# A change to a kernel

A Trainium2 kernel in raw Bass. Each change is traced through the code before it is run; then its result is given, and at the end why.

## The inputs

From the reference program:

~~~python
kernel_name = 'mk_perceiver_d1_seqx_r2_9a9e29'
~~~

The reference program's inputs, by name, type and shape:

~~~text
x: float32 [16, 64, 512]
ctx_1024: float32 [16, 1601, 512]
L0_xattn_Wq: float32 [512, 512]
L0_xattn_bq: float32 [512]
L0_xattn_Wk: float32 [512, 512]
L0_xattn_bk: float32 [512]
L0_xattn_Wv: float32 [512, 512]
L0_xattn_bv: float32 [512]
L0_attn_c_attn_w: float32 [1536, 512]
L0_attn_c_attn_b: float32 [1536]
L0_attn_q2l_w: float32 [32, 32]
L0_attn_q2l_b: float32 [32]
L0_attn_kv2l_w: float32 [32, 32]
L0_attn_kv2l_b: float32 [32]
L0_attn_l2o_w: float32 [32, 32]
L0_attn_l2o_b: float32 [32]
L0_attn_wqk_w: float32 [32, 32]
L0_attn_wqk_b: float32 [32]
L0_attn_cproj_w: float32 [512, 512]
L0_attn_cproj_b: float32 [512]
L0_ffn_W1: float32 [2048, 512]
L0_ffn_b1: float32 [2048]
L0_ffn_W2: float32 [512, 2048]
L0_ffn_b2: float32 [512]
~~~

## The kernel

This version passes the check below. Parts that the changes do not touch are left out, as marked.

~~~python
from contextlib import ExitStack
import numpy as np
from concourse import mybir
ALU = mybir.AluOpType
ACT = mybir.ActivationFunctionType
F32 = mybir.dt.float32
BF16 = mybir.dt.bfloat16
F8 = mybir.dt.float8e4
AX_X = mybir.AxisListType.X
P = 128
B, T, D = 16, 64, 512
S = 1601
PAIR = 2
NP = B // PAIR
KC = D // P
H, HD = 16, 32
GH = P // HD
F = 4 * D
FT = S // P
REM = S - FT * P
NT = FT + 1
KEYS = (401, 400, 400, 400)
KOFF = (0, 401, 801, 1201)
NG = len(KEYS)
KSLOTS, VSLOTS = 4, 6
LAG = 2
XSCALE = float(D) ** -0.5
ASCALE = float(HD) ** -0.5
EPS = 1e-5
QB = 127.0
ROUND = 12582912.0
NEG = -1e30
ROWS = {"lat": (0, 2 * HD), "bv": (64, D), "cpb": (64 + D, D), "b2": (64 + 2 * D, D), "b1": (64 + 3 * D, F)}
NCOLS = 3 * KC + 2 * KC + 2
def rows_of(t):
    return P if t < FT else REM
def build(nc, x, keys_in, vals_in, fold_in, wv_in, cp_in, ca_in, w1_in, w2_in, bd_in, wqk_in, cols_dram, rows_dram,
# ... lines 38 to 40 left out
    with ExitStack() as stack:
        def sb(name, shape, dt=F32):
            return stack.enter_context(nc.sbuf_tensor(name, shape, dt))
        signals = {}
        def sem(name):
            if name not in signals:
                signals[name] = stack.enter_context(nc.semaphore(name))
            return signals[name]
# ... lines 49 to 58 left out
        k_bd = sb("k_bd", [P, KC, GH, P])
# ... lines 60 to 70 left out
        qf_t = sb("qf_t", [P, KC, P])
# ... lines 72 to 78 left out
        mask = sb("mask", [P, T])
# ... lines 80 to 84 left out
        psum = stack.enter_context(nc.psum_tensor("psum", [P, 8, 512], F32))
        banks = [psum[:, n, :] for n in range(8)]
        def flat(t):
            return t[:, :, :].rearrange("p k n -> p (k n)")
        def col(n, w=1):
            return small[:, n:n + w]
        ln_cols = {1: 0, 2: 10, 3: 20}
        c_dot, m_grp, m_row, m_neg, e_bias, e_sum, e_rec = 30, 31, 35, 36, 37, 38, 39
        half, wqkb_col, bqbk, q_bias, prod = 40, 41, 42, 43, 47
# ... lines 94 to 100 left out
        w2_t = w2_raw[:, :].bitcast(F8).rearrange("p (k n) -> p k n", k=F // P)
        x1n = arena_a[:, 0:D]
        q_lat, k_lat, rope_tmp = arena_a[:, 0:D], arena_a[:, D:2 * D], arena_a[:, 2 * D:4 * D]
        att = arena_a[:, 0:H * T].rearrange("p (h k) -> p h k", h=H)
        att_two = arena_a[:, 0:H * T].rearrange("p (m k) -> p m k", k=2 * T)
        att_t = arena_a[:, H * T:2 * H * T].rearrange("p (m q) -> p m q", q=P)
        y_n = scores[:, 0:D]
        y_t = scores[:, D:2 * D].rearrange("p (k q) -> p k q", k=KC)
        ya_t = qf_t
        class Ffn:
            def __init__(self, j):
                base = f_arena[:, :]
                bf = base[:, F:2 * F].bitcast(BF16)
                self.hidden, self.x2n = base[:, 0:F], base[:, 0:D]
                self.hq, self.hq_t = bf[:, 0:F], bf[:, F:2 * F].rearrange("p (k q) -> p k q", q=P)
                self.xq, self.xq_t = bf[:, 0:D], bf[:, D:2 * D].rearrange("p (k q) -> p k q", k=KC)
                self.x2 = x2s[j % 2][:, :]
                self.at = ffn_cols[j % 2]
            def col(self, n, w=1):
                return col(self.at + n, w)
# ... lines 121 to 134 left out
        STAGE_NAMES = ("hid", "bf", "b1", "w2")
        def key_unit(c, h):
            at = (c % 2 * 2 + h) * 4 * KEYS[0]
            return key_ring[:, at:at + 4 * KEYS[c]].rearrange("p (k b s) -> p k b s", k=2, b=PAIR)
        def lat_dst(n):
            return wlat_t[:, n % KC, (n // KC) * D:(n // KC + 1) * D]
        N_LAT, N_OUT = 3 * KC, KC
        BOUT = N_LAT + N_OUT
        def unit_bank(u):
            return banks[2 + u % 6]
        def wait_unit(eng, u):
            if u < BOUT and u % 2 == 0:
                eng.wait_ge(sem("unit_act"), u // 2 + 1)
            else:
                eng.wait_ge(sem("unit_dve"), u // 2 + 1)
        def copy_keys(eng, g):
            r = slice(g * HD, (g + 1) * HD)
            to, at = k_bd[r, :, g, :], banks[6][r, :].rearrange("p (k q) -> p k q", k=KC)
            return eng.activation(to, at, ACT.Copy) if eng is nc.scalar else eng.tensor_copy(to, at)
        def copy_probs(eng, n):
            t0, t1 = 4 * n, min(4 * n + 4, NT)
            r = rows_of(t1 - 1)
            to = p_t[0:r, t0:t1, :].rearrange("p j q -> p (j q)")
            at = banks[2 + n][0:r, 0:(t1 - t0) * P]
            return eng.activation(to, at, ACT.Copy) if eng is nc.scalar else eng.tensor_copy(to, at)
        def q_rt(k):
            return xn_t if k == NP - 1 else x1n_t
        def stages_of(i):
            k = i - 1 if 1 <= i <= NP else None
            j = i - LAG if i >= LAG else None
            return k, j
        block = stack.enter_context(nc.Block())
        @block.sync
        def _(sp):
            def load_keys(i, c):
                for h in range(2):
                    if c >= 2:
                        sp.wait_ge(sem("s_half"), 8 * i + 2 * (c - 2) + h + 1)
                    elif i > 0:
                        sp.wait_ge(sem("s_half"), 8 * (i - 1) + 2 * (c + 2) + h + 1)
                    at = 8 * KOFF[c] + h * 4 * KEYS[c]
                    slot = c % 2 * 2 + h
                    to = key_ring[:, slot * 4 * KEYS[0]:slot * 4 * KEYS[0] + 4 * KEYS[c]]
                    sp.dma_start(to, keys_in[i, :, at:at + 4 * KEYS[c]]).then_inc(sem(f"keys_in{slot}"), 16)
            def load_vals(i, first, end):
                for t in range(first, end):
                    n = NT * i + t
                    if n >= VSLOTS:
                        sp.wait_ge(sem("pv"), n - VSLOTS + 1)
                    r = rows_of(t)
                    to = val_ring[0:r, n % VSLOTS, :, :].rearrange("p b d -> p (b d)")
                    sp.dma_start(to, vals_in[i, t, 0:r, :]).then_inc(sem(f"vals_in{n % VSLOTS}"), 16)
            def load_x(i):
                if i > 0:
                    sp.wait_ge(sem("xn"), i)
                    sp.wait_ge(sem("xb"), i)
                sp.dma_start(x_in[:, :], x_pairs[i]).then_inc(sem("x_in"), 16)
            def load_weight(src, n, stage):
                sp.dma_start(stages[stage], src[n]).then_inc(sem(f"stage_{STAGE_NAMES[stage]}"), 16)
# ... lines 194 to 208 left out
            sp.wait_ge(sem("unit"), KC)
# ... lines 210 to 253 left out
        def _(pool):
            nc.gpsimd.memset(ones[:, :], 1.0).then_inc(sem("ones"), 1)
            nc.gpsimd.memset(col(half), -0.5).then_inc(sem("half"), 1)
            nc.gpsimd.memset(col(round_col), ROUND).then_inc(sem("round"), 1)
            pool.wait_ge(sem("half"), 1)
            def rsqrt(n, value):
                pool.wait_ge(sem(f"ln{n}_var"), value)
                nc.gpsimd.tensor_tensor(col(ln_cols[n] + 9), col(ln_cols[n] + 8), col(half), ALU.pow).then_inc(sem(f"ln{n}_rstd"), 1)
            def add_bv(i):
                if i > 0:
                    pool.wait_ge(sem("x1"), i)
                pool.wait_ge(sem("x_in"), 16 * (i + 1))
                nc.gpsimd.tensor_tensor(xb[:, :], x_in[:, :], bv_row[:, :], ALU.add).then_inc(sem("xb"), 1)
            def add_b2(j):
                pool.wait_ge(sem("x2n"), j + 1)
                nc.gpsimd.tensor_tensor(x2s[j % 2][:, :], x2s[j % 2][:, :], b2_row[:, :], ALU.add).then_inc(sem("x2b"), 1)
            def add_bout(k):
                pool.wait_ge(sem("x1"), k + 1)
                if k >= 2:
                    pool.wait_ge(sem(f"stored{k % 2}"), 16 * (k // 2))
                elif k == 1:
                    pool.wait_ge(sem("tern_moved"), 1)
                else:
                    pool.wait_ge(sem("unit_dve"), BOUT // 2 + 1)
                    pool.wait_ge(sem("blat_out"), 3)
                nc.gpsimd.tensor_tensor(x2s[k % 2][:, :], x1[:, :], bout_row[:, :], ALU.add).then_inc(sem("x1b"), 1)
            rsqrt(1, 1)
            pool.wait_ge(sem("rows_in"), 16 * 3)
            add_bv(0)
            pool.wait_ge(sem("unit"), 2 * KC)
            nc.gpsimd.memset(k_bd[:, :, :, :], 0.0).then_inc(sem("k_zero"), 1)
            pool.wait_ge(sem("unit"), BOUT)
            nc.gpsimd.memset(v_bd[:, :, :, :, :], 0.0).then_inc(sem("v_zero"), 1)
            rsqrt(1, 2)
            for i in range(1, NP + 1):
                k, j = stages_of(i)
                rsqrt(2, k + 1)
# ... lines 291 to 298 left out
                if i == 1:
                    pool.wait_ge(sem("tern"), 5)
                    to = w2_raw[:, :].bitcast(F8)[:, 3 * F:4 * F].bitcast(F32)
                    nc.gpsimd.tensor_copy(to, x2s[1][:, :]).then_inc(sem("tern_moved"), 1)
            rsqrt(3, NP)
            add_b2(NP - 1)
        @block.tensor
        def _(pe):
            def transposes(bank, src, n):
                for m in range(n):
                    mm = nc.tensor.transpose(bank[:, m * P:(m + 1) * P], src(m), ident[:, :])
                return mm
            def product(bank, lhs, rhs, k=KC):
                for n in range(k):
                    mm = nc.tensor.matmul(bank, lhs(n), rhs(n), start=(n == 0), stop=(n == k - 1))
                return mm
            def keep_warm(n, at):
                for _ in range(n):
                    nc.tensor.matmul(at, ident[:, :], ident[:, :], start=True, stop=True)
            def query(i, bank):
                pe.wait_ge(sem("xnt_out"), i + 1)
                for m in range(KC):
                    mm = product(bank[:, m * P:(m + 1) * P], lambda k: wqk_fold[:, k, m * P:(m + 1) * P], lambda k: xn_t[:, k, :])
                mm.then_inc(sem("q"), 1)
            def turn_x(i, bank):
                pe.wait_ge(sem("xn"), i + 1)
                transposes(bank, lambda m: xn[:, m * P:(m + 1) * P], KC).then_inc(sem("xnt"), 1)
            def score(i, c):
# ... lines 327 to 332 left out
                elif c >= 2:
                    pe.wait_ge(sem("s_out"), 4 * i + c - 1)
                bank = banks[c % 2]
                for h in range(2):
# ... lines 337 to 341 left out
                    mm.then_inc(sem("s_half"), 1)
            def values(i, first, end):
                for t in range(first, end):
                    n = NT * i + t
                    pe.wait_ge(sem(f"vals_in{n % VSLOTS}"), 16 * (n // VSLOTS + 1))
                    if t % 4 == 0:
                        q = t // 4
                        pe.wait_ge(sem("pt_dve" if q % 2 else "pt_act"), 2 * i + q // 2 + 1)
                    r = rows_of(t)
                    for b in range(PAIR):
                        mm = nc.tensor.matmul(banks[0][b * T:(b + 1) * T, :], p_t[0:r, t, b * T:(b + 1) * T],
                                              val_ring[0:r, n % VSLOTS, b, :], start=(t == 0), stop=(t == NT - 1))
                    mm.then_inc(sem("pv"), 1)
            def probs(i, n):
                for t in range(4 * n, min(4 * n + 4, NT)):
                    r = rows_of(t)
                    mm = nc.tensor.transpose(banks[2 + n][0:r, (t % 4) * P:(t % 4 + 1) * P], scores[:, t * P:t * P + r], ident[:, :])
                mm.then_inc(sem("pt"), 1)
            def turn_y(i):
                pe.wait_ge(sem("yn"), i + 1)
                pe.wait_ge(sem("pt_act"), 2 * i + 2)
                transposes(banks[4], lambda m: y_n[:, m * P:(m + 1) * P], KC).then_inc(sem("yt"), 1)
            def project(i):
                pe.wait_ge(sem("yt_out"), i + 1)
                pe.wait_ge(sem("s_out"), 4 * i + 4)
                if i == 0:
                    pe.wait_ge(sem("wv_in"), 16)
                product(banks[1], lambda k: y_t[:, k, :], lambda k: wv_t[:, k, :]).then_inc(sem("wv"), 1)
            def f_turn(j, bank):
                f = Ffn(j)
                pe.wait_ge(sem("xq"), j + 1)
                to = bank.bitcast(BF16)
                for k in range(KC):
                    mm = nc.tensor.transpose(to[:, k * P:(k + 1) * P], f.xq[:, k * P:(k + 1) * P], ident_b[:, :])
                mm.then_inc(sem("f_xqt"), 1)
            def f_hidden(j, n):
                f = Ffn(j)
                if j == 0:
                    pe.wait_ge(sem("tern"), 4)
                pe.wait_ge(sem("xqt_out"), j + 1)
                product(banks[2 + n], lambda k: f.xq_t[:, k, :], lambda k: w1_t[:, k, n * D:(n + 1) * D]).then_inc(sem("f_h"), 1)
            def f_turn_hidden(j, n, bank):
                f = Ffn(j)
                pe.wait_ge(sem("hq"), 2 * j + n + 1)
                to = bank.bitcast(BF16)
                for k in range(8):
                    at = (8 * n + k) * P
                    mm = nc.tensor.transpose(to[:, k * P:(k + 1) * P], f.hq[:, at:at + P], ident_b[:, :])
                mm.then_inc(sem("f_hqt"), 1)
            def f_out_last(j, bank):
                f = Ffn(j)
                for k in range(F // P):
                    if k % 8 == 0:
                        pe.wait_ge(sem(f"hqt{k // 8}_out"), j + 1)
                    mm = nc.tensor.matmul(bank, f.hq_t[:, k, :], w2_t[:, k, :], start=(k == 0), stop=(k == F // P - 1))
                mm.then_inc(sem("f_o"), 1)
            def f_out(j, bank):
                f = Ffn(j)
                if j == 0:
                    pe.wait_ge(sem("tern"), 8)
                    pe.wait_ge(sem("tern_moved"), 1)
                pe.wait_ge(sem("hqt0_out"), j + 1)
                pe.wait_ge(sem("hqt1_out"), j + 1)
                product(bank, lambda k: f.hq_t[:, k, :], lambda k: w2_t[:, k, :], F // P).then_inc(sem("f_o"), 1)
            def a_turn_x(k):
                pe.wait_ge(sem("x1n"), k + 1)
                transposes(banks[7], lambda m: x1n[:, m * P:(m + 1) * P], KC).then_inc(sem("a_xt"), 1)
            def a_latent(k, r, bank):
                pe.wait_ge(sem("xt_out"), k + 1)
                product(bank, lambda m: x1n_t[:, m, :], lambda m: wlat_t[:, m, r * D:(r + 1) * D]).then_inc(sem("a_k" if r else "a_q"), 1)
            def a_values(k, bank):
                pe.wait_ge(sem("xt_out"), k + 1)
                for b in range(PAIR):
                    for m in range(KC):
                        w = wlat_t[:, m, 2 * D:3 * D].rearrange("p (m e l) -> p m e l", e=2, l=HD)
                        for e in range(2):
                            to = bank[e * T:(e + 1) * T, b * D // 2:(b + 1) * D // 2].rearrange("p (m l) -> p m l", l=HD)
                            mm = nc.tensor.matmul(to, x1n_t[:, m, b * T:(b + 1) * T], w[:, :, e, :], start=(m == 0), stop=(m == KC - 1))
                mm.then_inc(sem("a_v"), 1)
            def a_turn(k, name, src, bank):
                pe.wait_ge(sem("rope_q" if name == "a_qt" else "rope_k"), k + 1)
                transposes(bank, lambda m: src[:, m * P:(m + 1) * P], KC).then_inc(sem(name), 1)
            def a_query(k, bank):
                pe.wait_ge(sem("qt_out"), k + 1)
                if k == 0:
                    pe.wait_ge(sem("wqk_in"), 16)
                for m in range(KC):
                    mm = nc.tensor.matmul(bank[:, m * P:(m + 1) * P], wqk_bd[:, :], q_rt(k)[:, m, :], start=True, stop=True)
                mm.then_inc(sem("a_qf"), 1)
            def a_scores(k, n, bank):
                pe.wait_ge(sem("qf_out"), k + 1)
                pe.wait_ge(sem("kt0_out"), k + 1)
                pe.wait_ge(sem("kt1_out"), k + 1)
                w = GH * T
                for m in (2 * n, 2 * n + 1):
                    for b in range(PAIR):
                        at = bank[b * T:(b + 1) * T, m % 2 * w:(m % 2 + 1) * w].rearrange("p (g k) -> p g k", g=GH)
                        mm = nc.tensor.matmul(at, qf_t[:, m, b * T:(b + 1) * T], k_bd[:, m, :, b * T:(b + 1) * T], start=True, stop=True)
                mm.then_inc(sem("a_s"), 1)
            def a_probs(k, n, bank):
                pe.wait_ge(sem("norm"), k + 1 + (n if k == NP - 1 else 0))
                transposes(bank, lambda m: att_two[:, 4 * n + m, :], KC).then_inc(sem("a_pt"), 1)
            def a_mix(k):
                pe.wait_ge(sem("apt0_out"), k + 1)
                pe.wait_ge(sem("apt1_out"), k + 1)
# ... lines 447 to 454 left out
            def a_out(k, bank):
                pe.wait_ge(sem("ya_out"), k + 1)
                product(bank, lambda m: ya_t[:, m, :], lambda m: wout_t[:, m, :]).then_inc(sem("a_o"), 1)
            def lat_units(first, end):
                for u in range(first, end):
                    r, m = divmod(u, KC)
                    if m == 0:
                        pe.wait_ge(sem(f"ca_in{r}"), 16)
                    if u >= 6:
                        wait_unit(pe, u - 6)
                    for c in range(KC):
                        mm = nc.tensor.matmul(unit_bank(u)[:, c * P:(c + 1) * P], ca_raw[r][:, c, m * P:(m + 1) * P],
                                              bd_raw[:, min(r, 1), :], start=True, stop=True)
                    mm.then_inc(sem("unit"), 1)
            def out_units():
                pe.wait_ge(sem("cp_in"), 16)
                for n in range(N_OUT):
                    u = N_LAT + n
                    wait_unit(pe, u - 6)
                    nc.tensor.matmul(unit_bank(u), bd_raw[:, 2, :], cp_t[:, n, :], start=True, stop=True).then_inc(sem("unit"), 1)
                wait_unit(pe, BOUT - 6)
                pe.wait_ge(sem("cp_acc"), 1)
                nc.tensor.matmul(unit_bank(BOUT), l2ob_wide, cp_acc, start=True, stop=True).then_inc(sem("unit"), 1)
            def weight_mean(n, bank):
                pe.wait_ge(sem("abs_sum"), 4 + 8 * n)
                pe.wait_ge(sem("abs_dve"), 1)
                nc.tensor.matmul(bank[:, 0:8], ones[:, :], col(abs_sum + 8 * n, 8), start=True, stop=True).then_inc(sem("w_sum"), 1)
# ... lines 482 to 508 left out
            for i in range(NP):
# ... lines 510 to 516 left out
                    pe.wait_ge(sem("s_out"), 2)
# ... lines 518 to 572 left out
                if k is not None:
                    pe.wait_ge(sem("qt_out"), k + 1)
                else:
                    wait_unit(pe, N_LAT + 3)
                probs(i, 3)
                if k is not None:
                    pe.wait_ge(sem("kt0_out"), k + 1)
                    pe.wait_ge(sem("kt1_out"), k + 1)
                    a_query(k, banks[6])
                values(i, 0, 2)
                if k is not None:
                    pe.wait_ge(sem("v_out"), k + 1)
                    a_scores(k, 0, banks[7])
                    a_scores(k, 1, banks[6])
                values(i, 2, 5)
                if j is not None:
                    pe.wait_ge(sem("pt_dve"), 2 * i + 2)
                    f_out(j, banks[5])
                if i == 1:
                    pe.wait_ge(sem("pt_dve"), 2 * i + 2)
# ... lines 593 to 597 left out
                if k is not None:
                    pe.wait_ge(sem("as_out"), 2 * k + 2)
                    a_probs(k, 0, banks[7])
                    a_probs(k, 1, banks[6])
# ... lines 602 to 631 left out
            pe.wait_ge(sem("x1"), NP)
            a_query(k, banks[1])
            pe.wait_ge(sem("res"), ja)
            f_hidden(ja, 0)
            f_hidden(ja, 1)
            pe.wait_ge(sem("k_out"), k + 1)
            a_scores(k, 0, banks[7])
            a_scores(k, 1, banks[6])
            f_hidden(ja, 2)
            f_hidden(ja, 3)
            a_values(k, banks[0])
            pe.wait_ge(sem("as_out"), 2 * k + 1)
            a_probs(k, 0, banks[7])
            pe.wait_ge(sem("as_out"), 2 * k + 2)
            a_probs(k, 1, banks[6])
            pe.wait_ge(sem("xqt_out"), ja + 1)
            pe.wait_ge(sem("fh_out"), 4 * ja + 1)
            a_mix(k)
            a_out(k, banks[1])
            pe.wait_ge(sem("apt1_out"), k + 1)
# ... lines 652 to 671 left out
        def _(act):
            def load(dst, src, signal):
                act.dma_start(dst, src).then_inc(sem(signal), 16)
            def row(name):
                at, w = ROWS[name]
                return rows_dram[:, at:at + w].to_broadcast([P, w])
            def copy(to, at):
                return nc.scalar.activation(to, at, ACT.Copy)
            load(col(raw_cols, NCOLS), cols_dram, "cols_in")
# ... lines 681 to 692 left out
            def turn_x_out(i, bank):
                act.wait_ge(sem("xnt"), i + 1)
                copy(flat(xn_t), bank).then_inc(sem("xnt_out"), 1)
            def unit_out(u):
                act.wait_ge(sem("unit"), u + 1)
                copy(lat_dst(u) if u < N_LAT else wout_t[:, u - N_LAT, :], unit_bank(u)).then_inc(sem("unit_act"), 1)
            def abs_part(n, which, part, stage, loads):
                act.wait_ge(sem(f"stage_{STAGE_NAMES[stage]}"), 16 * loads)
                at = 2 * which + part
                if 4 * n + at:
                    act.wait_ge(sem("abs_sum"), 4 * n + at)
                src = stages[stage][:, part * F // 2:(part + 1) * F // 2]
                nc.scalar.activation(abs_junk, src, ACT.Abs, accum_out=col(abs_sum + 8 * n + at)).then_inc(sem("abs_sum"), 1)
            def gelu(j):
                f = Ffn(j)
                for n in range(4):
                    act.wait_ge(sem("fh_out"), 4 * j + n + 1)
                    part = f.hidden[:, n * D:(n + 1) * D]
                    nc.scalar.activation(part, part, ACT.Gelu).then_inc(sem("gelu"), 1)
            def hq_out(j, n, bank):
                act.wait_ge(sem("f_hqt"), 2 * j + n + 1)
                copy(Ffn(j).hq_t[:, 8 * n:8 * n + 8, :].rearrange("p k q -> p (k q)"), bank.bitcast(BF16)).then_inc(sem(f"hqt{n}_out"), 1)
            def xt_out(k):
                act.wait_ge(sem("a_xt"), k + 1)
                copy(flat(x1n_t), banks[7]).then_inc(sem("xt_out"), 1)
            def qt_out(k, bank):
                act.wait_ge(sem("a_qt"), k + 1)
                copy(flat(q_rt(k)), bank).then_inc(sem("qt_out"), 1)
            def qf_out(k, bank):
                act.wait_ge(sem("a_qf"), k + 1)
                nc.scalar.activation(flat(qf_t), bank, ACT.Identity, bias=col(wqkb_col)).then_inc(sem("qf_out"), 1)
            def att_exp(k):
                for h in range(H):
                    if h == 0:
                        act.wait_ge(sem("a_max"), k + 1)
                    done = nc.scalar.activation(att[:, h, :], att[:, h, :], ACT.Exp, bias=col(a_neg + h), accum_out=col(a_sum + h))
                done.then_inc(sem("a_exp"), 1)
            def att_exp_half(k, n):
                act.wait_ge(sem("a_max"), k + n + 1)
                for h in range(8 * n, 8 * n + 8):
                    done = nc.scalar.activation(att[:, h, :], att[:, h, :], ACT.Exp, bias=col(a_neg + h), accum_out=col(a_sum + h))
                done.then_inc(sem("a_exp"), 1)
            def att_out(k, bank):
                act.wait_ge(sem("a_pt"), 2 * k + 1)
                copy(att_t[:, 0:4, :].rearrange("p m q -> p (m q)"), bank).then_inc(sem("apt0_out"), 1)
            def mix_out(k):
                act.wait_ge(sem("a_y"), k + 1)
                copy(flat(ya_t), banks[2]).then_inc(sem("ya_out"), 1)
            def probs_out(i, n):
                act.wait_ge(sem("pt"), 4 * i + n + 1)
                copy_probs(nc.scalar, n).then_inc(sem("pt_act"), 1)
            turn_x_out(0, banks[7])
            for i in range(NP):
# ... lines 746 to 758 left out
                if i == 1:
                    abs_part(1, 0, 0, 3, 2)
                    abs_part(1, 0, 1, 3, 2)
                act.wait_ge(sem("c_bias"), i + 1)
                nc.scalar.activation(scores[:, :], scores[:, :], ACT.Exp, bias=col(e_bias), scale=XSCALE,
                                     accum_out=col(e_sum)).then_inc(sem("exp"), 1)
                if k is not None:
                    qt_out(k, banks[5])
                    act.wait_ge(sem("a_kt"), k + 1)
                    act.wait_ge(sem("k_zero"), 1)
                    for g in range(2):
                        done = copy_keys(nc.scalar, g)
                    done.then_inc(sem("kt0_out"), 1)
                probs_out(i, 0)
                if k is not None:
                    qf_out(k, banks[6])
                probs_out(i, 2)
                if i == 1:
                    for which, stage in ((1, 2), (2, 0), (3, 1)):
# ... lines 778 to 783 left out
                if k is not None:
                    att_out(k, banks[7])
                act.wait_ge(sem("yt"), i + 1)
                copy(y_t.rearrange("p k q -> p (k q)"), banks[4]).then_inc(sem("yt_out"), 1)
                if k is not None:
                    mix_out(k)
            def hidden_scaled(j, parts):
                f = Ffn(j)
                act.wait_ge(sem("round"), 1)
                act.wait_ge(sem("h_rs"), j - NP + 3)
                for n in parts:
                    part = f.hidden[:, n * F // 2:(n + 1) * F // 2]
                    nc.scalar.activation(part, part, ACT.Identity, bias=col(round_col), scale=f.col(h_rs)).then_inc(sem("h_scaled"), 1)
            def gelu_part(j, n):
                f = Ffn(j)
                act.wait_ge(sem("fh_out"), 4 * j + n + 1)
                part = f.hidden[:, n * D:(n + 1) * D]
                nc.scalar.activation(part, part, ACT.Gelu).then_inc(sem("gelu"), 1)
            k, ja, jb = NP - 1, NP - 2, NP - 1
            xt_out(k)
            qt_out(k, banks[0])
            act.wait_ge(sem("a_kt"), k + 1)
            for g in range(2):
                done = copy_keys(nc.scalar, g)
            done.then_inc(sem("kt0_out"), 1)
            qf_out(k, banks[1])
            att_exp_half(k, 0)
            att_exp_half(k, 1)
            att_out(k, banks[7])
            gelu_part(ja, 0)
            gelu_part(ja, 1)
# ... lines 815 to 819 left out
            hq_out(ja, 1, banks[4])
            act.wait_ge(sem("f_xqt"), jb + 1)
            copy(flat(Ffn(jb).xq_t), banks[2].bitcast(BF16)[:, 0:D]).then_inc(sem("xqt_out"), 1)
            gelu(jb)
            hidden_scaled(jb, (1,))
            hq_out(jb, 0, banks[7])
        @block.vector
        def _(dve):
            vec = nc.vector
            steps = iter(range(1, 10000))
            def step(done):
                done.then_inc(sem("dve_step"), 1)
                dve.wait_ge(sem("dve_step"), next(steps))
            def over_rows(ap, n):
                return ap.unsqueeze(2).to_broadcast([P, ap.shape[1], n])
            def per_head(ap, m):
                return ap.unsqueeze(1).to_broadcast([P, m, ap.shape[1]])
            def moments(n, src):
                at = ln_cols[n]
                step(vec.bn_stats(col(at, 6), src))
                step(vec.bn_aggr(col(at + 6, 2), col(at, 6)))
                vec.tensor_scalar(col(at + 8), col(at + 7), EPS, None, ALU.add).then_inc(sem(f"ln{n}_var"), 1)
            def normalise(n, src, dst, value, done):
                at = ln_cols[n]
                dve.wait_ge(sem(f"ln{n}_rstd"), value)
                vec.tensor_scalar(dst, src, col(at + 6), col(at + 9), ALU.subtract, ALU.mult).then_inc(sem(done), 1)
            def norm_x(i):
                dve.wait_ge(sem("x_in"), 16 * (i + 1))
                moments(1, x_in[:, :])
                if i > 0:
                    dve.wait_ge(sem("xnt"), i)
                normalise(1, x_in[:, :], xn[:, :], i + 1, "xn")
            def norm_x1(k):
                dve.wait_ge(sem("x1"), k + 1)
                moments(2, x1[:, :])
                if k > 0:
                    dve.wait_ge(sem("a_pt"), 2 * k)
                else:
                    dve.wait_ge(sem("unit"), BOUT)
                normalise(2, x1[:, :], x1n, k + 1, "x1n")
            def quantize(f, src, dst, am, rec, rs, sc, wcol, done, parts=1):
                step(vec.tensor_scalar(f.col(am), f.col(am), EPS, None, ALU.max))
                vec.tensor_scalar(f.col(sc), f.col(am), col(wcol), None, ALU.mult)
                step(vec.reciprocal(f.col(rec), f.col(am)))
                step(vec.tensor_scalar(f.col(rs), f.col(rec), QB, None, ALU.mult))
                w = src.shape[1] // parts
                for n in range(parts):
                    part, to = src[:, n * w:(n + 1) * w], dst[:, n * w:(n + 1) * w]
                    step(vec.tensor_scalar(part, part, f.col(rs), ROUND, ALU.mult, ALU.add))
                    vec.tensor_scalar(to, part, ROUND, QB, ALU.subtract, ALU.min).then_inc(sem(done), 1)
            def norm_x2(j):
                f = Ffn(j)
                dve.wait_ge(sem("x2"), j + 1)
                moments(3, f.x2)
# ... lines 874 to 883 left out
            def xq_out(j, bank):
                dve.wait_ge(sem("f_xqt"), j + 1)
                vec.tensor_copy(flat(Ffn(j).xq_t), bank.bitcast(BF16)[:, 0:D]).then_inc(sem("xqt_out"), 1)
            def hidden_out(j, n):
                f = Ffn(j)
                if j == 0 and n == 0:
                    dve.wait_ge(sem("b1_in"), 16 * 4)
                dve.wait_ge(sem("f_h"), 4 * j + n + 1)
                vec.scalar_tensor_tensor(f.hidden[:, n * D:(n + 1) * D], banks[2 + n], f.col(x_sc), b1_row[:, n * D:(n + 1) * D],
                                         ALU.mult, ALU.add).then_inc(sem("fh_out"), 1)
            def hidden_max(j):
                f = Ffn(j)
                for n in range(4):
                    dve.wait_ge(sem("gelu"), 4 * j + n + 1)
                    last = vec.tensor_reduce(f.col(h_max + n), f.hidden[:, n * D:(n + 1) * D], AX_X, ALU.max, apply_absolute_value=True)
                step(last)
            def hidden_quant(j):
                f = Ffn(j)
                step(vec.tensor_reduce(f.col(h_am), f.col(h_max, 4), AX_X, ALU.max))
                quantize(f, f.hidden, f.hq, h_am, h_rec, h_rs, h_sc, wq + 1, "hq", 2)
            def hq_out(j, bank):
                dve.wait_ge(sem("f_hqt"), 2 * j + 2)
                vec.tensor_copy(Ffn(j).hq_t[:, 8:16, :].rearrange("p k q -> p (k q)"), bank.bitcast(BF16)).then_inc(sem("hqt1_out"), 1)
            def result(j, bank):
                f = Ffn(j)
                dve.wait_ge(sem("f_o"), j + 1)
                dve.wait_ge(sem("x2b"), j + 1)
                vec.scalar_tensor_tensor(f.x2, bank, f.col(h_sc), f.x2, ALU.mult, ALU.add).then_inc(sem("res"), 1)
            def latent_out(k, r):
                name = ("q", "k")[r]
                dve.wait_ge(sem(f"a_{name}"), k + 1)
                vec.tensor_tensor(arena_a[:, r * D:(r + 1) * D], banks[6 + r], blat_row[:, r * D:(r + 1) * D], ALU.add).then_inc(sem(f"{name}_out"), 1)
            def rotate(k, r):
                name = ("q", "k")[r]
                dve.wait_ge(sem(f"{name}_out"), k + 1)
                if k > 0:
                    dve.wait_ge(sem("a_y"), k)
                at = arena_a[:, r * D:(r + 1) * D]
                tmp = rope_tmp[:, r * D:(r + 1) * D]
                pairs = at.rearrange("p (h m e) -> p h m e", h=H, e=2)
                turned = tmp.rearrange("p (h m e) -> p h m e", h=H, e=2)
                sin = rope[:, 1, :].rearrange("p (m e) -> p m e", e=2)
                for e in range(2):
                    swapped = vec.tensor_tensor(turned[:, :, :, e], pairs[:, :, :, 1 - e], per_head(sin[:, :, e], H), ALU.mult)
                step(swapped)
                heads = at.rearrange("p (h l) -> p h l", l=HD)
                step(vec.tensor_tensor(heads, heads, per_head(rope[:, 0, :], H), ALU.mult))
                vec.tensor_tensor(at, at, tmp, ALU.add).then_inc(sem(f"rope_{name}"), 1)
            def values_out(k, bank):
                dve.wait_ge(sem("a_v"), k + 1)
                dve.wait_ge(sem("v_zero"), 1)
                for e in range(2):
                    r = slice(e * T, (e + 1) * T)
                    bias = blat_row[r, 2 * D:3 * D].rearrange("p (m e l) -> p m e l", e=2, l=HD)[:, :, e, :]
                    done = vec.tensor_tensor(v_bd[r, :, :, e, :], bank[r, :].rearrange("p (b m l) -> p b m l", b=PAIR, l=HD),
                                             bias.unsqueeze(1).to_broadcast([T, PAIR, H // 2, HD]), ALU.add)
                done.then_inc(sem("v_out"), 1)
            def keys_out(k, copy):
                dve.wait_ge(sem("a_kt"), k + 1)
                dve.wait_ge(sem("k_zero"), 1)
                for g in range(2, GH):
                    done = copy(vec, g)
                done.then_inc(sem("kt1_out"), 1)
            def att_max(k, bank0, bank1):
                for n, bank in enumerate((bank0, bank1)):
                    dve.wait_ge(sem("a_s"), 2 * k + n + 1)
                    vec.scalar_tensor_tensor(att[:, 8 * n:8 * n + 8, :], bank.rearrange("p (h k) -> p h k", h=8), ASCALE,
                                             per_head(mask[:, :], 8), ALU.mult, ALU.add).then_inc(sem("as_out"), 1)
                dve.wait_ge(sem("as_out"), 2 * k + 2)
                vec.tensor_reduce(col(a_neg, H), att, AX_X, ALU.max, negate=True).then_inc(sem("a_max"), 1)
            def att_max_half(k, n, bank):
                dve.wait_ge(sem("a_s"), 2 * k + n + 1)
                vec.scalar_tensor_tensor(att[:, 8 * n:8 * n + 8, :], bank.rearrange("p (h k) -> p h k", h=8), ASCALE,
                                         per_head(mask[:, :], 8), ALU.mult, ALU.add).then_inc(sem("as_out"), 1)
                dve.wait_ge(sem("as_out"), 2 * k + n + 1)
                vec.tensor_reduce(col(a_neg + 8 * n, 8), att[:, 8 * n:8 * n + 8, :], AX_X, ALU.max, negate=True).then_inc(sem("a_max"), 1)
            def att_norm(k, first=0, end=H):
                dve.wait_ge(sem("a_exp"), k + 1 + first // 8)
                step(vec.reciprocal(col(a_sum + first, end - first), col(a_sum + first, end - first)))
                heads = att[:, first:end, :]
                vec.tensor_tensor(heads, heads, over_rows(col(a_sum + first, end - first), T), ALU.mult).then_inc(sem("norm"), 1)
            def att_out(k, bank):
                dve.wait_ge(sem("a_pt"), 2 * k + 2)
                vec.tensor_copy(att_t[:, 4:8, :].rearrange("p m q -> p (m q)"), bank).then_inc(sem("apt1_out"), 1)
            def add_x2(k, bank):
                dve.wait_ge(sem("a_o"), k + 1)
                dve.wait_ge(sem("x1b"), k + 1)
                vec.tensor_tensor(x2s[k % 2][:, :], bank, x2s[k % 2][:, :], ALU.add).then_inc(sem("x2"), 1)
            def score_out(i, c):
                dve.wait_ge(sem("s_half"), 8 * i + 2 * c + 2)
                vec.tensor_scalar(scores[:, KOFF[c]:KOFF[c] + KEYS[c]], banks[c % 2][:, 0:KEYS[c]], 1.0, None, ALU.mult, ALU.max,
                                  accum_out=col(m_grp + c)).then_inc(sem("s_out"), 1)
            def probs_out(i, n):
                dve.wait_ge(sem("pt"), 4 * i + n + 1)
                copy_probs(vec, n).then_inc(sem("pt_dve"), 1)
            def shift(i):
                step(vec.tensor_tensor_reduce(scores[:, 0:D], xn[:, :], kb_row[:, :], 1.0, 0.0, ALU.mult, ALU.add, col(c_dot)))
                vec.tensor_scalar(col(c_dot), col(c_dot), col(bqbk), None, ALU.add).then_inc(sem("c_shift"), 1)
            def row_max(i):
                dve.wait_ge(sem("s_out"), 4 * i + 4)
                dve.wait_ge(sem("c_shift"), i + 1)
                step(vec.tensor_reduce(col(m_row), col(m_grp, NG), AX_X, ALU.max))
                step(vec.tensor_scalar(col(m_neg), col(m_row), col(c_dot), -XSCALE, ALU.add, ALU.mult))
                vec.tensor_scalar(col(e_bias), col(c_dot), XSCALE, col(m_neg), ALU.mult, ALU.add).then_inc(sem("c_bias"), 1)
            def query_out(i, bank):
                dve.wait_ge(sem("q"), i + 1)
                vec.tensor_tensor(qk_t[:, :, :], bank.rearrange("p (k q) -> p k q", k=KC), over_rows(col(q_bias, KC), P),
                                  ALU.add).then_inc(sem("qk"), 1)
            def unit_out(u):
                dve.wait_ge(sem("unit"), u + 1)
                if u < N_LAT:
                    done = vec.tensor_copy(lat_dst(u), unit_bank(u))
                elif u < BOUT:
                    done = vec.tensor_copy(wout_t[:, u - N_LAT, :], unit_bank(u))
                else:
                    dve.wait_ge(sem("rows_in"), 16 * 3)
                    done = vec.tensor_tensor(bout_row[:, :], unit_bank(u), bout_row[:, :], ALU.add)
                done.then_inc(sem("unit_dve"), 1)
            def weight_scale(n, bank):
                total = col(abs_tot + n)
                dve.wait_ge(sem("w_sum"), n + 1)
                step(vec.tensor_reduce(total, bank[:, 0:8], AX_X, ALU.add))
                step(vec.tensor_scalar(total, total, 1.0 / (D * F), EPS, ALU.mult, ALU.max))
                vec.tensor_scalar(col(wq + n), total, 1.0 / QB, None, ALU.mult)
                vec.tensor_scalar(col(wsc + 2 * n), total, 0.5, None, ALU.mult)
                vec.tensor_scalar(col(wsc + 2 * n + 1), total, -0.5, None, ALU.mult).then_inc(sem("w_mean"), 1)
                dve.wait_ge(sem("w_mean"), n + 1)
            def ternary(n, block, stage, loads, dst=None):
                if dst is None:
                    dst = (w1_raw, w2_raw)[n][:, :].bitcast(F8)[:, block * F:(block + 1) * F]
                dve.wait_ge(sem(f"stage_{STAGE_NAMES[stage]}"), 16 * loads)
                step(vec.tensor_scalar(dst, stages[stage], col(wsc + 2 * n + 1), None, ALU.is_lt, saturate=False))
                vec.scalar_tensor_tensor(dst, stages[stage], col(wsc + 2 * n), dst, ALU.is_gt, ALU.subtract, saturate=False).then_inc(sem("tern"), 1)
            def abs_rows(which, stage):
                dve.wait_ge(sem(f"stage_{STAGE_NAMES[stage]}"), 16)
                halves = stages[stage].rearrange("p (n w) -> p n w", n=2)
                return vec.tensor_reduce(col(abs_sum + 2 * which, 2), halves, AX_X, ALU.add, apply_absolute_value=True)
# ... lines 1021 to 1059 left out
            for i in range(NP):
# ... lines 1061 to 1067 left out
                if i == 0:
# ... lines 1069 to 1073 left out
                    weight_scale(0, banks[1])
                    dve.wait_ge(sem("unit"), N_LAT)
                    ternary(0, 3, 3, 1)
                if j is not None:
# ... lines 1078 to 1095 left out
                if i == 0:
# ... lines 1097 to 1099 left out
                    step(vec.tensor_tensor(cp_acc, cp_acc, cp_t[:, 2, :], ALU.add))
                    vec.tensor_tensor(cp_acc, cp_acc, cp_t[:, 3, :], ALU.add).then_inc(sem("cp_acc"), 1)
                score_out(i, 3)
                row_max(i)
                if k is not None:
                    values_out(k, banks[7])
                    keys_out(k, copy_keys)
                if i == 0:
                    unit_out(13)
                    unit_out(15)
                    unit_out(16)
                probs_out(i, 1)
                probs_out(i, 3)
                dve.wait_ge(sem("exp"), i + 1)
                vec.reciprocal(col(e_rec), col(e_sum)).then_inc(sem("c_rec"), 1)
                if k is not None:
                    att_max(k, banks[7], banks[6])
                if i + 1 < NP:
                    norm_x(i + 1)
                if i == 0:
                    ternary(0, 2, 2, 1)
                    ternary(0, 0, 0, 1)
                if i == 1:
# ... lines 1123 to 1131 left out
                dve.wait_ge(sem("c_rec"), i + 1)
                vec.tensor_scalar(y_n, banks[0], col(e_rec), None, ALU.mult).then_inc(sem("yn"), 1)
                if k is not None:
                    att_out(k, banks[6])
# ... lines 1136 to 1143 left out
                if k is not None:
                    dve.wait_ge(sem("x1b"), k + 1)
                    dve.wait_ge(sem("x1n"), k + 1)
                vec.tensor_tensor(x1[:, :], banks[1], xb[:, :], ALU.add).then_inc(sem("x1"), 1)
                norm_x1(i)
                if k is not None:
# ... lines 1150 to 1152 left out
            def hidden_scale(j):
                f = Ffn(j)
                step(vec.tensor_reduce(f.col(h_am), f.col(h_max, 4), AX_X, ALU.max))
                step(vec.tensor_scalar(f.col(h_am), f.col(h_am), EPS, None, ALU.max))
                vec.tensor_scalar(f.col(h_sc), f.col(h_am), col(wq + 1), None, ALU.mult)
                step(vec.reciprocal(f.col(h_rec), f.col(h_am)))
                vec.tensor_scalar(f.col(h_rs), f.col(h_rec), QB, None, ALU.mult).then_inc(sem("h_rs"), 1)
            def hidden_round(j, n):
                f = Ffn(j)
                part, to = f.hidden[:, n * F // 2:(n + 1) * F // 2], f.hq[:, n * F // 2:(n + 1) * F // 2]
                vec.tensor_scalar(to, part, ROUND, QB, ALU.subtract, ALU.min).then_inc(sem("hq"), 1)
            k, ja, jb = NP - 1, NP - 2, NP - 1
            norm_x2(ja)
            quant_x2(ja)
            latent_out(k, 0)
            rotate(k, 0)
            latent_out(k, 1)
            rotate(k, 1)
            xq_out(ja, banks[2])
            keys_out(k, copy_keys)
            hidden_out(ja, 0)
            att_max_half(k, 0, banks[7])
            att_max_half(k, 1, banks[6])
            hidden_out(ja, 1)
            hidden_out(ja, 2)
            hidden_out(ja, 3)
            att_norm(k, 0, 8)
            values_out(k, banks[0])
            att_norm(k, 8, 16)
# ... lines 1182 to 1204 left out
NAMES = ["x", "ctx_1024", "L0_xattn_Wq", "L0_xattn_bq", "L0_xattn_Wk", "L0_xattn_bk", "L0_xattn_Wv", "L0_xattn_bv",
# ... lines 1206 to 1208 left out
def shape_constants():
    inv_freq = 1.0 / 10000.0 ** (np.arange(0, HD, 2, dtype=np.float32) / np.float32(HD))
    freqs = np.outer(np.arange(T, dtype=np.float32), inv_freq.astype(np.float32))
    cos = np.repeat(np.cos(freqs), 2, axis=1)
    sin = np.repeat(np.sin(freqs), 2, axis=1) * np.tile([-1.0, 1.0], HD // 2)
    rope = np.tile(np.stack([cos, sin], axis=1), (PAIR, 1, 1)).astype(np.float32)
    seen = np.arange(T)[None, :] <= np.arange(P)[:, None] % T
    return {"ident": np.eye(P, dtype=np.float32), "rope": rope, "mask": np.where(seen, 0.0, NEG).astype(np.float32)}
def by_rows(w):
    return w.reshape(-1, P, w.shape[1]).transpose(1, 0, 2)
def blocks_on_diagonal(w):
    out = np.zeros((P, P), np.float32)
    for g in range(GH):
        out[g * HD:(g + 1) * HD, g * HD:(g + 1) * HD] = w
    return out
# ... lines 1224 to 1249 left out
def kernel(**inputs):
# ... lines 1251 to 1256 left out
    args = [nc.dram_tensor("in_" + n, v.shape, F32, kind="ExternalInput").ap() for n, v in given.items()]
    out = nc.dram_tensor("out", (B, T, D), F32, kind="ExternalOutput").ap()
# ... lines 1259 to 1262 left out
~~~

## The check

Each version is built for the chip and then run in the instruction-level simulator with its race detector on. The run must end, and the outputs must be finite and agree with the reference within bounds. A version can fail by a data race, a semaphore race, a deadlock, NaN or inf, wrong values, a read of memory that it has not written, or a refusal by the build. The simulator fills memory that was never written with NaN and refuses most reads of bytes that still belong to an earlier tile. The race detector takes semaphore waits and drains, with what follows from them, as order. Queue order serves between TensorE's matmuls and transposes, except in the row-tile case below; on another engine it does not order a compute instruction's write after an earlier compute instruction's read, whatever the distance. It also counts as data races, when nothing orders them, two engines on one PSUM bank and 32-partition quadrant, reads included; two matmuls from different row tiles of one tiling mode into one bank and quadrant; and two Pool instructions in which different Q7 cores both read or both write the same 16 partitions, the cores being counted from each operand's start partition. A wait on an engine's compute instruction covers its earlier compute instructions. Most reads of SBUF or PSUM bytes last written under another tensor's name are refused, padding included.

## Change 1, to the kernel above

~~~diff
--- before.py
+++ after.py
@@ -104,6 +104,7 @@
         att = arena_a[:, 0:H * T].rearrange("p (h k) -> p h k", h=H)
         att_two = arena_a[:, 0:H * T].rearrange("p (m k) -> p m k", k=2 * T)
         att_t = arena_a[:, H * T:2 * H * T].rearrange("p (m q) -> p m q", q=P)
+        k_t = k_bd[:, :, :, :].rearrange("p c g k -> p (c g k)")[:, 0:D].rearrange("p (m k) -> p m k", m=KC)
         y_n = scores[:, 0:D]
         y_t = scores[:, D:2 * D].rearrange("p (k q) -> p k q", k=KC)
         ya_t = qf_t
@@ -147,10 +148,6 @@
                 eng.wait_ge(sem("unit_act"), u // 2 + 1)
             else:
                 eng.wait_ge(sem("unit_dve"), u // 2 + 1)
-        def copy_keys(eng, g):
-            r = slice(g * HD, (g + 1) * HD)
-            to, at = k_bd[r, :, g, :], banks[6][r, :].rearrange("p (k q) -> p k q", k=KC)
-            return eng.activation(to, at, ACT.Copy) if eng is nc.scalar else eng.tensor_copy(to, at)
         def copy_probs(eng, n):
             t0, t1 = 4 * n, min(4 * n + 4, NT)
             r = rows_of(t1 - 1)
@@ -280,8 +277,6 @@
             rsqrt(1, 1)
             pool.wait_ge(sem("rows_in"), 16 * 3)
             add_bv(0)
-            pool.wait_ge(sem("unit"), 2 * KC)
-            nc.gpsimd.memset(k_bd[:, :, :, :], 0.0).then_inc(sem("k_zero"), 1)
             pool.wait_ge(sem("unit"), BOUT)
             nc.gpsimd.memset(v_bd[:, :, :, :, :], 0.0).then_inc(sem("v_zero"), 1)
             rsqrt(1, 2)
@@ -364,6 +359,8 @@
             def project(i):
                 pe.wait_ge(sem("yt_out"), i + 1)
                 pe.wait_ge(sem("s_out"), 4 * i + 4)
+                if i > 0:
+                    pe.wait_ge(sem("as_out"), 2 * i)
                 if i == 0:
                     pe.wait_ge(sem("wv_in"), 16)
                 product(banks[1], lambda k: y_t[:, k, :], lambda k: wv_t[:, k, :]).then_inc(sem("wv"), 1)
@@ -428,16 +425,16 @@
                 for m in range(KC):
                     mm = nc.tensor.matmul(bank[:, m * P:(m + 1) * P], wqk_bd[:, :], q_rt(k)[:, m, :], start=True, stop=True)
                 mm.then_inc(sem("a_qf"), 1)
-            def a_scores(k, n, bank):
+            def a_scores(k, m, first):
                 pe.wait_ge(sem("qf_out"), k + 1)
-                pe.wait_ge(sem("kt0_out"), k + 1)
-                pe.wait_ge(sem("kt1_out"), k + 1)
-                w = GH * T
-                for m in (2 * n, 2 * n + 1):
+                pe.wait_ge(sem("kt_out"), k + 1)
+                for g in range(GH):
+                    r = slice(g * HD, (g + 1) * HD)
                     for b in range(PAIR):
-                        at = bank[b * T:(b + 1) * T, m % 2 * w:(m % 2 + 1) * w].rearrange("p (g k) -> p g k", g=GH)
-                        mm = nc.tensor.matmul(at, qf_t[:, m, b * T:(b + 1) * T], k_bd[:, m, :, b * T:(b + 1) * T], start=True, stop=True)
-                mm.then_inc(sem("a_s"), 1)
+                        at = banks[first + g if g < 2 else 4 + g][b * T:(b + 1) * T, m * T:(m + 1) * T]
+                        mm = nc.tensor.matmul(at, qf_t[r, m, b * T:(b + 1) * T], k_t[r, m, b * T:(b + 1) * T], start=True, stop=True)
+                if m % 2:
+                    mm.then_inc(sem("a_s"), 1)
             def a_probs(k, n, bank):
                 pe.wait_ge(sem("norm"), k + 1 + (n if k == NP - 1 else 0))
                 transposes(bank, lambda m: att_two[:, 4 * n + m, :], KC).then_inc(sem("a_pt"), 1)
@@ -576,14 +573,14 @@
                     wait_unit(pe, N_LAT + 3)
                 probs(i, 3)
                 if k is not None:
-                    pe.wait_ge(sem("kt0_out"), k + 1)
-                    pe.wait_ge(sem("kt1_out"), k + 1)
+                    pe.wait_ge(sem("kt_out"), k + 1)
                     a_query(k, banks[6])
                 values(i, 0, 2)
                 if k is not None:
                     pe.wait_ge(sem("v_out"), k + 1)
-                    a_scores(k, 0, banks[7])
-                    a_scores(k, 1, banks[6])
+                    pe.wait_ge(sem("s_out"), 4 * i + 4)
+                    for m in range(KC):
+                        a_scores(k, m, 1)
                 values(i, 2, 5)
                 if j is not None:
                     pe.wait_ge(sem("pt_dve"), 2 * i + 2)
@@ -635,14 +632,13 @@
             f_hidden(ja, 0)
             f_hidden(ja, 1)
             pe.wait_ge(sem("k_out"), k + 1)
-            a_scores(k, 0, banks[7])
-            a_scores(k, 1, banks[6])
+            for m in range(KC):
+                a_scores(k, m, 0)
             f_hidden(ja, 2)
             f_hidden(ja, 3)
+            pe.wait_ge(sem("as_out"), 2 * k + 2)
             a_values(k, banks[0])
-            pe.wait_ge(sem("as_out"), 2 * k + 1)
             a_probs(k, 0, banks[7])
-            pe.wait_ge(sem("as_out"), 2 * k + 2)
             a_probs(k, 1, banks[6])
             pe.wait_ge(sem("xqt_out"), ja + 1)
             pe.wait_ge(sem("fh_out"), 4 * ja + 1)
@@ -764,11 +760,6 @@
                                      accum_out=col(e_sum)).then_inc(sem("exp"), 1)
                 if k is not None:
                     qt_out(k, banks[5])
-                    act.wait_ge(sem("a_kt"), k + 1)
-                    act.wait_ge(sem("k_zero"), 1)
-                    for g in range(2):
-                        done = copy_keys(nc.scalar, g)
-                    done.then_inc(sem("kt0_out"), 1)
                 probs_out(i, 0)
                 if k is not None:
                     qf_out(k, banks[6])
@@ -802,10 +793,6 @@
             k, ja, jb = NP - 1, NP - 2, NP - 1
             xt_out(k)
             qt_out(k, banks[0])
-            act.wait_ge(sem("a_kt"), k + 1)
-            for g in range(2):
-                done = copy_keys(nc.scalar, g)
-            done.then_inc(sem("kt0_out"), 1)
             qf_out(k, banks[1])
             att_exp_half(k, 0)
             att_exp_half(k, 1)
@@ -938,23 +925,24 @@
                     done = vec.tensor_tensor(v_bd[r, :, :, e, :], bank[r, :].rearrange("p (b m l) -> p b m l", b=PAIR, l=HD),
                                              bias.unsqueeze(1).to_broadcast([T, PAIR, H // 2, HD]), ALU.add)
                 done.then_inc(sem("v_out"), 1)
-            def keys_out(k, copy):
+            def keys_out(k):
                 dve.wait_ge(sem("a_kt"), k + 1)
-                dve.wait_ge(sem("k_zero"), 1)
-                for g in range(2, GH):
-                    done = copy(vec, g)
-                done.then_inc(sem("kt1_out"), 1)
-            def att_max(k, bank0, bank1):
-                for n, bank in enumerate((bank0, bank1)):
-                    dve.wait_ge(sem("a_s"), 2 * k + n + 1)
-                    vec.scalar_tensor_tensor(att[:, 8 * n:8 * n + 8, :], bank.rearrange("p (h k) -> p h k", h=8), ASCALE,
-                                             per_head(mask[:, :], 8), ALU.mult, ALU.add).then_inc(sem("as_out"), 1)
+                vec.tensor_copy(flat(k_t), banks[6]).then_inc(sem("kt_out"), 1)
+            def masked(k, first, m, end):
+                heads = att.rearrange("p (m g) k -> p g m k", g=GH)
+                for half, bank in enumerate((first, 6)):
+                    at = psum[:, bank:bank + 2, m * T:end * T].rearrange("p g (m k) -> p g m k", k=T)
+                    seen = mask[:, :].unsqueeze(1).unsqueeze(1).to_broadcast([P, 2, end - m, T])
+                    done = vec.scalar_tensor_tensor(heads[:, 2 * half:2 * half + 2, m:end, :], at, ASCALE, seen, ALU.mult, ALU.add)
+                return done
+            def att_max(k, first):
+                dve.wait_ge(sem("a_s"), 2 * k + 2)
+                masked(k, first, 0, KC).then_inc(sem("as_out"), 2)
                 dve.wait_ge(sem("as_out"), 2 * k + 2)
                 vec.tensor_reduce(col(a_neg, H), att, AX_X, ALU.max, negate=True).then_inc(sem("a_max"), 1)
-            def att_max_half(k, n, bank):
+            def att_max_half(k, n, first):
                 dve.wait_ge(sem("a_s"), 2 * k + n + 1)
-                vec.scalar_tensor_tensor(att[:, 8 * n:8 * n + 8, :], bank.rearrange("p (h k) -> p h k", h=8), ASCALE,
-                                         per_head(mask[:, :], 8), ALU.mult, ALU.add).then_inc(sem("as_out"), 1)
+                masked(k, first, 2 * n, 2 * n + 2).then_inc(sem("as_out"), 1)
                 dve.wait_ge(sem("as_out"), 2 * k + n + 1)
                 vec.tensor_reduce(col(a_neg + 8 * n, 8), att[:, 8 * n:8 * n + 8, :], AX_X, ALU.max, negate=True).then_inc(sem("a_max"), 1)
             def att_norm(k, first=0, end=H):
@@ -1103,7 +1091,7 @@
                 row_max(i)
                 if k is not None:
                     values_out(k, banks[7])
-                    keys_out(k, copy_keys)
+                    keys_out(k)
                 if i == 0:
                     unit_out(13)
                     unit_out(15)
@@ -1113,7 +1101,7 @@
                 dve.wait_ge(sem("exp"), i + 1)
                 vec.reciprocal(col(e_rec), col(e_sum)).then_inc(sem("c_rec"), 1)
                 if k is not None:
-                    att_max(k, banks[7], banks[6])
+                    att_max(k, 1)
                 if i + 1 < NP:
                     norm_x(i + 1)
                 if i == 0:
@@ -1169,10 +1157,10 @@
             latent_out(k, 1)
             rotate(k, 1)
             xq_out(ja, banks[2])
-            keys_out(k, copy_keys)
+            keys_out(k)
             hidden_out(ja, 0)
-            att_max_half(k, 0, banks[7])
-            att_max_half(k, 1, banks[6])
+            att_max_half(k, 0, 0)
+            att_max_half(k, 1, 0)
             hidden_out(ja, 1)
             hidden_out(ja, 2)
             hidden_out(ja, 3)
~~~

### Trace

**Step 1, the hunks in order.**
- `k_t` names the first D=512 columns of `k_bd` as [P, 4, 128].
- `copy_keys` goes.
- Pool's `k_bd` memset, `k_zero` and its wait on `unit` >= 8 go.
- `project` gains a wait on `as_out` >= 2i for bank 1.
- `a_scores(k, m, first)` does eight 32-row matmuls per m, to banks first, first+1, 6 and 7, with `a_s` incremented after m=1 and m=3.
- The loop call waits on `kt_out` and `s_out`, and uses first=1.
- The tail call uses first=0, and `as_out` >= 2k+2 moves ahead of `a_values` (bank 0).
- ScalarE's key copies and `kt0_out` go.
- `keys_out` is one VectorE copy of bank 6 to `k_t`, incrementing `kt_out`.
- `masked` reads two bank pairs and writes `att`. `att_max` increments `as_out` by 2, and `att_max_half` by 1 per half.
- The call sites follow.

**Step 2, are the bytes of `k_t` written before they are read?** `vec.tensor_copy(flat(k_t), banks[6])` fills all 128 partitions by 512 columns, under the tensor `k_bd`. `a_scores` waits on `kt_out` >= k+1. The first trip is k=0 with wait value 1. The last is k=7 with wait value 8, which the tail `keys_out` supplies. Zeros are no longer needed, because each product takes only partitions 32g to 32g+31. The printed waits on `kt0_out`, `kt1_out` and `k_zero` are all gone. The next copy into `k_t` follows `att_max` of the previous k on VectorE. That waited on `a_s` >= 2k+2, which the last score matmul raises, so the old reads are finished.

**Step 3, layout and values.** Group g of chunk m is head 4m+g. The matmul puts it in that group's bank, columns 64m to 64m+63, and batch b at partitions 64b. `heads` is `att` viewed as "p g m k" from "(m g)". Half 0 takes g=0,1 from `first` and `first+1`, and half 1 takes g=2,3 from banks 6 and 7. The shapes are [128, 2, 4, 64] in the loop and [128, 2, 2, 64] in the tail, with the mask broadcast to match. Values agree with the old layout.

**Step 4, do row tiles collide with each other?** The operands start at partitions 0, 32, 64 and 96. The Trainium skill's PSUM page says different row tiles may not be in one bank together. With first=1 the groups use banks 1, 2, 6 and 7; with first=0 they use 0, 1, 6 and 7. One group always keeps one bank. The two batches have separate output partitions. Each product has K=32 and sets start, and nothing accumulates across products, so clearing written bits loses no partial sum. This suspicion closes with `banks[first + g if g < 2 else 4 + g]`.

**Step 5, loop banks, middle trip i=4, k=3.** Bank 1 last held scores c=3. `score_out` raises `s_out` to 20, and the new wait is for 4i+4=20. Bank 2 held `probs(i, 0)`. Its ScalarE copy raises `pt_act` to 9, and `values(i, 0, 2)` waits for 2i+1=9 at t=0. Bank 6 held the query, read by `qf_out`, which is waited at 4. Bank 7 held values, covered by `v_out` >= 4. The `a_s` increments bring it to 7 and 8, and `att_max` waits for 8, so it reads only after every score matmul. The second masked instruction raises `as_out` to 8, which covers the first. `a_probs` waits for 8 before banks 7 and 6 are reused, and `project` waits for 2i=8 before bank 1. Trip i=1 gives 2 for both, and i=7 gives 14. The loop use closes. The body of `a_mix` is left out, but it comes after the PE wait on `as_out` >= 8 that stands ahead of `a_probs`.

**Step 6, is the new operand form legal?** `masked` gives `scalar_tensor_tensor` three free dimensions and one PSUM tensor input, with the mask in SBUF. The advanced-details page of the Trainium skill allows a PSUM read over several banks. `values_out` already uses three free dimensions, but on `tensor_tensor`. The Trainium skill does not give the pattern limit of `scalar_tensor_tensor`. This stays an open build risk.

**Step 7, tail banks before the scores, k=7.** Bank 0 was read by `qt_out(k, banks[0])` and bank 1 by `qf_out`. Both precede `qf_out` reaching 8 on ScalarE. Bank 6 was read by `keys_out`, giving `kt_out` 8. Bank 7 was read by `latent_out(k, 1)`, and PE waits on `k_out` >= 8. The entry closes.

**Step 8, tail halves: can VectorE read while PE still writes?** PE runs `for m in range(KC): a_scores(k, m, 0)`. After m=1 the final matmul raises `a_s` to 2·7+1=15. PE continues with m=2 and m=3. Their waits, `qf_out` >= 8 and `kt_out` >= 8, are already met. They write banks 0, 1, 6 and 7, columns 128 to 255, on partitions 0 to 127.

VectorE runs `att_max_half(k, 0, 0)`, which waits on `a_s` >= 15. `masked(k, 0, 0, 2)` then reads banks 0 and 1, and after them 6 and 7, columns 0 to 127, on the same partitions. The columns differ, but each bank and quadrant is the same.

**Step 9, does another line order the pair?** Reads after the writes would need `a_s` >= 16. VectorE waits for that only in `att_max_half(k, 1, 0)`, after the first reads. The preceding `hidden_out(ja, 0)` waits on `f_h` for a product issued before the scores. Writes after the reads would need PE to wait on `as_out` >= 15 between m=1 and m=2, and no such wait exists. PE's `as_out` >= 16 comes after all four m, before `a_values`. The old code put half 0 in bank 7 and half 1 in bank 6, so the same early wait was safe there. Here both halves share all four banks. The PSUM page states that TensorE writing and VectorE reading one bank and quadrant collide even at disjoint columns. The suspicion leads to an unordered pair.

**Step 10, remaining tail use.** `a_values` in bank 0 and both `a_probs` follow `as_out` >= 16. `att_norm` and `att_exp_half` keep their waits, with head ranges 0–7 and 8–15 matching m=0,1 and m=2,3. No further fault appears.

**Step 11, weighing.** The tail bank conflict between PE scores for m=2,3 and VectorE's first masked half is unordered on every schedule, and the detector counts it. A refusal over the operand dimensions would come earlier, but it is only possible. No deadlock or wrong indexing was found. The forecast is a data race, a PSUM bank conflict in the tail.

Verdict before the run: it fails with a data race (chance of passing: 4 in 100).

### Result

The version was refused by the build.

~~~text
AssertionError: scalar_tensor_tensor: in1 lowers to [[64, 128], [0, 2], [0, 4], [1, 64]], which has 3 free dimensions of more than one element; the compiler back end takes at most two besides the partition dimension (contiguous dimensions merge: slice or rearrange the operand so that they do, or issue one scalar_tensor_tensor per outer index) (the compiler back end: "ScalarTensorTensor instruction requires 2D or 3D inputs")
  line 813, in build: @block.vector
  line 1104, in _: att_max(k, 1)
  line 940, in att_max: masked(k, first, 0, KC).then_inc(sem("as_out"), 2)
  line 936, in masked: done = vec.scalar_tensor_tensor(heads[:, 2 * half:2 * half + 2, m:end, :], at, ASCALE, seen, ALU.mult, ALU.add)
~~~

## Trying a fix

The message refuses in1 of `scalar_tensor_tensor`: [64, 128] is the partition dimension, then [0, 2], [0, 4] and [1, 64] are three free dimensions, where two are allowed. They are the mask `seen`, broadcast over 2 banks, `end - m` = 4 chunks and 64 keys. The line that sets it off is `done = vec.scalar_tensor_tensor(...)` in `masked`, first reached from `att_max(k, 1)`; the tail's [2, 2, 64] has the same slip. One instruction per group and bank leaves two dimensions.

Behind it stands the race of steps 8 and 9: both tail halves share four banks, so the first read must wait for `a_s` 2k+2. Delaying VectorE keeps PE's new order. `then_inc(sem("as_out"), 2)` becomes two increments of 1, as the Trainium skill's Quick Reference asks of compute semaphores.

~~~diff
--- before.py
+++ after.py
@@ -929,19 +929,20 @@
                 dve.wait_ge(sem("a_kt"), k + 1)
                 vec.tensor_copy(flat(k_t), banks[6]).then_inc(sem("kt_out"), 1)
-            def masked(k, first, m, end):
+            def masked(groups, first, m, end):
                 heads = att.rearrange("p (m g) k -> p g m k", g=GH)
-                for half, bank in enumerate((first, 6)):
-                    at = psum[:, bank:bank + 2, m * T:end * T].rearrange("p g (m k) -> p g m k", k=T)
-                    seen = mask[:, :].unsqueeze(1).unsqueeze(1).to_broadcast([P, 2, end - m, T])
-                    done = vec.scalar_tensor_tensor(heads[:, 2 * half:2 * half + 2, m:end, :], at, ASCALE, seen, ALU.mult, ALU.add)
+                for g in groups:
+                    bank = banks[first + g if g < 2 else 4 + g]
+                    at = bank[:, m * T:end * T].rearrange("p (m k) -> p m k", k=T)
+                    done = vec.scalar_tensor_tensor(heads[:, g, m:end, :], at, ASCALE, per_head(mask[:, :], end - m), ALU.mult, ALU.add)
                 return done
             def att_max(k, first):
                 dve.wait_ge(sem("a_s"), 2 * k + 2)
-                masked(k, first, 0, KC).then_inc(sem("as_out"), 2)
+                masked(range(2), first, 0, KC).then_inc(sem("as_out"), 1)
+                masked(range(2, GH), first, 0, KC).then_inc(sem("as_out"), 1)
                 dve.wait_ge(sem("as_out"), 2 * k + 2)
                 vec.tensor_reduce(col(a_neg, H), att, AX_X, ALU.max, negate=True).then_inc(sem("a_max"), 1)
             def att_max_half(k, n, first):
-                dve.wait_ge(sem("a_s"), 2 * k + n + 1)
-                masked(k, first, 2 * n, 2 * n + 2).then_inc(sem("as_out"), 1)
+                dve.wait_ge(sem("a_s"), 2 * k + 2)
+                masked(range(GH), first, 2 * n, 2 * n + 2).then_inc(sem("as_out"), 1)
                 dve.wait_ge(sem("as_out"), 2 * k + n + 1)
                 vec.tensor_reduce(col(a_neg + 8 * n, 8), att[:, 8 * n:8 * n + 8, :], AX_X, ALU.max, negate=True).then_inc(sem("a_max"), 1)
~~~

Each instruction now has at most a chunk and a key dimension, so the refusal should go. `as_out` still gains 2 per pair. PE issues all four tail chunks without waiting for `as_out`, so `a_s` 16 arrives without a deadlock and the tail bank conflict closes. What remains is a fault the refusal hid: a left-out wait on a removed semaphore, or a left-out use of banks 0, 1 or 2. That is less likely than a pass. Chance of passing: 77 in 100.

The patched version passed the check.

The run confirms that the patched code builds and passes the check; the patched version was not run on a chip. It cures the refusal. The later `a_s` wait orders the tail pair by the code, but no run showed that race, nor that an increment of 2 is refused; no hunk was tested alone. Given up: one instruction per bank pair, and the overlap of the first tail half with the products for m=2 and 3.

## Why change 1 failed

The deciding rule comes from the build message, which names in1 and quotes a limit for inputs. The output `heads[:, 2 * half:2 * half + 2, m:end, :]` has three free dimensions as well: by the code it steps 64 for g, 256 for m and 1 for k, so no neighbouring pair merges. The message does not show whether the limit holds for the output too; the patch brings it to two in either case. Before the change each instruction took one bank, with heads and keys as its free dimensions.

On a chip. The build refuses this version, so no program exists and nothing reaches a chip.

The trace in hindsight. Step 6 counted three free dimensions in `masked` and then left them as "an open build risk", and step 11 ranked a refusal below the race. The printed code hinted at the limit: every printed `scalar_tensor_tensor` of the kernel before the change has at most two free dimensions, as with `per_head(mask[:, :], 8)`. Step 6 compared with `values_out`, a `tensor_tensor`, and never wrote out the steps and counts of the mask and of `heads`.

The race of steps 8 and 9 was not reached, since the build stopped first; by the code it stands. In step 4, "One group always keeps one bank" holds only within the loop or within the tail: by `banks[first + g if g < 2 else 4 + g]`, bank 1 holds group 0 with first=1 and group 1 with first=0. The loop's PE wait on `as_out` keeps these two uses apart, so no fault follows.

To carry over. When a change adds a dimension to an operand of a `scalar_tensor_tensor`, write out [step, count] for both inputs, and for the output as a precaution, merge what is contiguous, and check that at most two free dimensions of more than one element remain. A broadcast counts too: in the message the mask's [0, 2] and [0, 4] stand as two dimensions.
